# A change to a kernel

A Trainium2 kernel in raw Bass. Each change is traced through the code before it is run; then its result is given, and at the end why.

## The inputs

From the reference program:

~~~python
kernel_name = 'mk_adaln_attn_ffn_d1_seqx_r8_8a01f5'
~~~

The reference program's inputs, by name, type and shape:

~~~text
x: float32 [64, 32, 512]
itok_B_0_15: int32 [64]
itok_B_0_7: int32 [64]
L0_cond_weights: float32 [16, 32, 32]
L0_attn_Wq: float32 [512, 512]
L0_attn_Wk: float32 [128, 512]
L0_attn_Wv: float32 [128, 512]
L0_attn_Wo: float32 [512, 512]
L0_cond2_W: float32 [512, 512]
L0_cond2_Wr: float32 [8, 512]
L0_cond2_A: float32 [8, 16, 512]
L0_cond2_B: float32 [8, 512, 16]
L0_ffn_W: float32 [512, 512]
L0_ffn_bias: float32 [512]
L0_ffn_A: float32 [16, 16, 512]
L0_ffn_Bf: float32 [16, 512, 16]
L0_ffn_coeffs: float32 [16]
L0_ffn_scales: float32 [16]
~~~

## The kernel

This version passes the check below. Parts that the changes do not touch are left out, as marked.

~~~python
from contextlib import ExitStack
import concourse.bass as bass
from concourse import mybir
import numpy as np
P = 128
NSEQ, S, D = 64, 32, 512
SEQ_PER_TILE = P // S
TILES = NSEQ // SEQ_PER_TILE
PAIRS = TILES // 2
SLOTS = 2 * SEQ_PER_TILE
HKV, REP, HD = 8, 4, 16
C = D // P
QKV = D + 2 * HKV * HD
E2, R2 = 8, 16
EF = 16
ROUT = E2 * R2 + E2
FW = ROUT + D
HALF = FW // 2
OUT_A = HALF - ROUT
LANG_BIAS = 5.0
SCALING = 2.0
MASKED = -1.0e30
GATE_STEPS = 13
F32 = mybir.dt.float32
F32R = mybir.dt.float32r
I32 = mybir.dt.int32
U32 = mybir.dt.uint32
ALU = mybir.AluOpType
ACT = mybir.ActivationFunctionType
AX = mybir.AxisListType
K_COS, K_SIN, K_MASK, K_IOTA, K_ID = 0, HD, 2 * HD, 2 * HD + S, 2 * HD + S + E2
K_ALL = K_ID + P
LOOP_FROM, LOOP_TO = 2, PAIRS - 2
def program(nc, x, xT, cond, lang, wcond, wqkv, wo, w2, a2r, b2, wf, af, bf, coeffs, scales, bias, consts, out):
    x_t = x.rearrange("(n b) c f -> n (b c) f", b=SEQ_PER_TILE)
# ... lines 36 to 38 left out
    with ctx:
        def sb(name, shape, dt=F32):
            return ctx.enter_context(nc.sbuf_tensor(name, shape, dt))
        def pb(name, shape):
            return ctx.enter_context(nc.psum_tensor(name, shape, F32))
        def sem(name):
            return ctx.enter_context(nc.semaphore(name))
        def pair_of(name, shape):
            return sb(name + "_hi", shape, F32R), sb(name + "_lo", shape, F32R)
# ... lines 48 to 50 left out
        mask = const[:, K_MASK:K_MASK + S]
        iota = const[:, K_IOTA:K_IOTA + E2]
        ident = const[:, K_ID:K_ID + P]
        cond_sb = sb("cond_sb", [1, NSEQ], I32)
        wqkv_raw = sb("wqkv_raw", [P, C, QKV])
        wqkv_hi, wqkv_lo = pair_of("wqkv", [P, C, QKV])
        wo_raw = sb("wo_raw", [P, C, D])
        wo_hi, wo_lo = pair_of("wo", [P, C, D])
        w2_sb = sb("w2_sb", [P, C, D])
        wf_sb = sb("wf_sb", [P, C, D])
        wfull = sb("wfull", [P, C, D])
        a2r_sb = sb("a2r_sb", [P, C, ROUT])
        b2_sb = sb("b2_sb", [P, C, E2 * R2])
        af_sb = sb("af_sb", [P, 2, D])
        bf_sb = sb("bf_sb", [P, 2, D])
# ... lines 66 to 78 left out
        QT = sb("QT", [P, 2, SEQ_PER_TILE, REP, S])
        Kbd = sb("Kbd", [P, 2, HKV, P])
        Vbd = sb("Vbd", [P, 2, SEQ_PER_TILE, 2, 64])
        v_dram = nc.dram_tensor("v_scratch", [2, P, P], F32).ap()
# ... lines 83 to 86 left out
        PTs = sb("PTs", [P, 2, 2, P])
        oT_hi, oT_lo = pair_of("oT", [P, REP, 2, SEQ_PER_TILE, S])
        xres = sb("xres", [P, C, 2 * P])
        x1 = sb("x1", [P, C, 2 * P])
        x1_hi, x1_lo = pair_of("x1T", [P, C, 2 * P])
        ids = sb("ids", [P, 2], I32)
        lbias = sb("lbias", [P, E2])
        logits = sb("logits", [P, E2])
        top8 = sb("top8", [P, E2])
        idx8 = sb("idx8", [P, E2], U32)
        idxf = sb("idxf", [P, 2])
        gs = sb("gs", [P, 8])
        g_a = sb("g_a", [P, E2])
        gates = sb("gates", [P, E2])
        gh = sb("gh", [P, E2 * R2])
        ghT_hi, ghT_lo = pair_of("ghT", [P, P])
        y = sb("y", [P, 2, D])
        b_mix = pb("b_mix", [P, 512])
        b_qkv = pb("b_qkv", [P, 1024])
        b_out0 = pb("b_out0", [P, 512])
        b_out1 = pb("b_out1", [P, 512])
        b_s = pb("b_s", [P, 512])
        b_pt = pb("b_pt", [P, 512])
        b_o = pb("b_o", [P, 512])
        b_out = [b_out0, b_out1]
        names = """const_in cond_in wqkv_in wo_in prep_in bias_in zeroed wqkv_h wqkv_l wo_h wo_l
            scaled wprod wfull_sb fused_sb fused_h fused_l a2r_h a2r_l
            mixed hT_h hT_l q_done kv_done rope_terms roped v_out qT kT qT_sb kT_sb
            scored masked maxed shifted expd summed inverted normed pT pT_sb pv oT_h oT_l
            wo_done x1_sum x1_h x1_l fin gate_steps gate_exp gated ghT ghT_h ghT_l fin2 y_sb
            xres_in ids_in sp_passed"""
        sm = {n: sem(n) for n in names.split()}
# ... lines 119 to 124 left out
        def steps(engine, body):
            for i in range(-2, LOOP_FROM):
                body(i, i)
            with engine.Fori(LOOP_FROM, LOOP_TO) as i:
                body(i, LOOP_FROM)
            for i in range(LOOP_TO, PAIRS + 2):
                body(i, i)
        def pair(k):
            return 0 <= k < PAIRS
        block = ctx.enter_context(nc.Block())
        @block.sync
        def _(sp):
# ... lines 137 to 140 left out
            def settled():
                sp.wait_ge(sm["cond_in"], 16)
            def load_x(n, t):
                settled()
                sp.dma_start(xt[:, t, :], x_t[2 * n + t]).then_inc(x_in[t], 16)
                for b in range(SEQ_PER_TILE):
                    at = 8 * n + 4 * t + b
                    which = sp.value_load(cond_sb[0:1, bass.ds(at, 1)], min_val=0, max_val=15)
                    sp.dma_start(wbd[S * b:S * b + S, t, S * b:S * b + S],
                                 wcond[bass.ds(which, 1)].rearrange("a c d -> (a c) d")).then_inc(w_in[t], 16)
            def spread_v(t):
                src = v_dram[t].rearrange("(k b) (h g d) -> k (b h) g d", b=SEQ_PER_TILE, h=2, g=4)
                for g in range(4):
                    dst = Vbd[S * g:S * g + S, t, :, :, HD * g:HD * g + HD]
                    sp.dma_start(dst.rearrange("p b h d -> p (b h) d"), src[:, :, g, :]).then_inc(v_in[t], 16)
            def passed():
                sp.sem_inc(sm["sp_passed"], 1)
            def v_to_dram(n, k, t):
                sp.wait_ge(sm["v_out"], 2 * n + t + 1)
                if k > 0:
                    passed()
                    sp.wait_ge(v_in[t], 64 * n)
                sp.dma_start(v_dram[t].rearrange("(k b) c -> b k c", b=SEQ_PER_TILE),
                             vst[:, t, :]).then_inc(v_scr[t], 16)
            def spread_k(n, k, t):
                sp.wait_ge(sm["kT_sb"], 2 * n + t + 1)
                for g in range(HKV):
                    r = slice(HD * g, HD * g + HD)
                    sp.dma_start(Kbd[r, t, g, :], kst[r, t, :]).then_inc(k_in[t], 16)
            def body(i, k):
                if pair(k + 2):
                    if k > -2:
                        sp.wait_ge(sm["mixed"], 2 * (i + 1) + 1)
                    load_x(i + 2, 0)
                if pair(k - 1):
                    if k > 1:
                        sp.wait_ge(sm["gated"], 2 * (i - 2) + 2)
                    settled()
                    sp.dma_start(ids[:, :], lang[i - 1]).then_inc(sm["ids_in"], 16)
                if pair(k):
                    sp.wait_ge(v_scr[1], 16 * (i + 1))
                    if k > 0:
                        passed()
                        sp.wait_ge(sm["pv"], 8 * i)
                    spread_v(1)
                if pair(k - 2):
                    sp.wait_ge(sm["y_sb"], 2 * (2 * (i - 2) + 2))
                    settled()
                    sp.dma_start(out_t[2 * (i - 2) + 1], y[:, 1, :]).then_inc(stored[1], 16)
                if pair(k + 1):
                    v_to_dram(i + 1, k + 1, 0)
                if pair(k + 2):
                    if k > -2:
                        sp.wait_ge(sm["mixed"], 2 * (i + 1) + 2)
                    load_x(i + 2, 1)
                if pair(k + 1):
                    spread_k(i + 1, k + 1, 0)
                if pair(k):
                    if k > 0:
                        sp.wait_ge(sm["x1_sum"], 2 * (i - 1) + 2)
                    settled()
                    sp.dma_start(xres[:, :, :], xT_p[:, :, bass.ds(i * (2 * P), 2 * P)]).then_inc(sm["xres_in"], 16)
                if pair(k + 1):
                    sp.wait_ge(v_scr[0], 16 * (i + 2))
                    if k >= 0:
                        passed()
                        sp.wait_ge(sm["pv"], 8 * i + 4)
                    spread_v(0)
                    v_to_dram(i + 1, k + 1, 1)
                if pair(k - 1):
                    sp.wait_ge(sm["y_sb"], 2 * (2 * (i - 1) + 1))
                    settled()
                    sp.dma_start(out_t[2 * (i - 1)], y[:, 0, :]).then_inc(stored[0], 16)
                if pair(k + 1):
                    spread_k(i + 1, k + 1, 1)
# ... lines 216 to 220 left out
        def _(pool):
            nc.gpsimd.memset(wbd[:, :, :], 0.0).then_inc(sm["zeroed"], 1)
            nc.gpsimd.memset(Kbd[:, :, :, :], 0.0).then_inc(sm["zeroed"], 1)
            nc.gpsimd.memset(Vbd[:, :, :, :, :], 0.0).then_inc(sm["zeroed"], 1)
            def subtract(dst, full, high, signal):
                nc.gpsimd.tensor_tensor(dst, full, high.bitcast(F32), ALU.subtract).then_inc(signal, 1)
            def shift(i, s):
                pool.wait_ge(sm["maxed"], 8 * i + s + 1)
                m = rowmax[:, s % 2, :].unsqueeze(2).broadcast_to([P, HKV, S])
                nc.gpsimd.tensor_tensor(att[:, s % 4], att[:, s % 4], m, ALU.subtract).then_inc(sm["shifted"], 1)
            def normalise(i, s):
                pool.wait_ge(sm["inverted"], 8 * i + s + 1)
                r = rowinv[:, s % 2, :].unsqueeze(2).broadcast_to([P, HKV, S])
                nc.gpsimd.tensor_tensor(att[:, s % 4], att[:, s % 4], r, ALU.mult).then_inc(sm["normed"], 1)
            def rope_sum(n, t):
                pool.wait_ge(sm["rope_terms"], 3 * (2 * n + t) + 3)
                nc.gpsimd.tensor_tensor(qk[:, :, :], rope_cos[:, :, :], rope_sin[:, :, :],
                                        ALU.add).then_inc(sm["roped"], 1)
            def x1_low(p, h):
                pool.wait_ge(sm["x1_h"], 2 * p + h + 1)
                subtract(x1_lo[:, 2 * h:2 * h + 2, :], x1[:, 2 * h:2 * h + 2, :],
                         x1_hi[:, 2 * h:2 * h + 2, :], sm["x1_l"])
            def fused_low(m):
                pool.wait_ge(sm["fused_h"], m + 1)
                if m < C:
                    subtract(fw_lo[:, m, ROUT:FW], fused[:, m % 2, :], fw_hi[:, m, ROUT:FW], sm["fused_l"])
                else:
                    subtract(bc_lo[:, :], fused[:, m % 2, :], bc_hi[:, :], sm["fused_l"])
            def body(i, k):
                for s in range(SLOTS):
                    if pair(k):
                        shift(i, s)
                    if s == 2 and pair(k + 1):
                        rope_sum(i + 1, 0)
                    if s == 7 and pair(k + 1):
                        rope_sum(i + 1, 1)
                    if s == 3 and pair(k - 1):
                        x1_low(i - 1, 0)
                    if pair(k):
                        normalise(i, s)
                    if s == 3 and pair(k - 1):
                        x1_low(i - 1, 1)
                    if k == 0 and s == 0:
                        pool.wait_ge(sm["wo_h"], 1)
                        subtract(wo_lo[:, :, :], wo_raw[:, :, :], wo_hi[:, :, :], sm["wo_l"])
                        pool.wait_ge(sm["a2r_h"], 1)
                        subtract(fw_lo[:, :, 0:ROUT], a2r_sb[:, :, :], fw_hi[:, :, 0:ROUT], sm["a2r_l"])
                    if k == 0 and 4 <= s:
                        fused_low(s - 4)
                if k == 0:
                    fused_low(C)
            steps(pool, body)
        @block.scalar
        def _(act):
# ... lines 275 to 277 left out
            for dst, src in ((af_sb[:, :, :], af), (bf_sb[:, :, :], bf), (wf_sb[:, :, :], wf),
                             (w2_sb[:, :, :], w2), (b2_sb[:, :, :], b2), (a2r_sb[:, :, :], a2r),
                             (cw[:, 0, :], coeffs), (cw[:, 1, :], scales)):
                act.dma_start(dst, src).then_inc(sm["prep_in"], 16)
            act.dma_start(bias_sb[:, :], bias.rearrange("(a n) -> a n", a=1).broadcast_to([P, D])
                          ).then_inc(sm["bias_in"], 16)
            act.wait_ge(sm["wqkv_in"], 32)
            for c in range(C):
                nc.scalar.copy(wqkv_hi[:, c, :], wqkv_raw[:, c, :]).then_inc(sm["wqkv_h"], 1)
            def mix_high(n, t):
                act.wait_ge(sm["mixed"], 2 * n + t + 1)
                nc.scalar.copy(hT_hi[:, t].rearrange("p c n -> p (c n)"), b_mix[:, :]).then_inc(sm["hT_h"], 1)
            def value_copy(n, k, t):
                act.wait_ge(sm["kv_done"], 2 * n + t + 1)
                if k > 0:
                    act.wait_ge(v_scr[t], 16 * n)
                nc.scalar.copy(vst[:, t, :], b_qkv[:, D + P:D + 2 * P]).then_inc(sm["v_out"], 1)
            def qk_copy(n, k, t):
                act.wait_ge(sm["qT"], 2 * n + t + 1)
                src = b_qkv[:, 0:D].rearrange("p (r b s) -> p b r s", r=REP, b=SEQ_PER_TILE)
                nc.scalar.copy(QT[:, t], src).then_inc(sm["qT_sb"], 1)
                act.wait_ge(sm["kT"], 2 * n + t + 1)
                if k > 0:
                    act.wait_ge(k_in[t], 128 * n)
                nc.scalar.copy(kst[:, t, :], b_qkv[:, D:D + P]).then_inc(sm["kT_sb"], 1)
            def probs_T_copy(i, k, s):
                act.wait_ge(sm["pT"], 8 * i + s + 1)
                if k > 0 or s >= 2:
                    act.wait_ge(sm["pv"], 8 * i + s - 1)
                nc.scalar.copy(PTs[:, s % 2].rearrange("p h n -> p (h n)"), b_pt[:, 0:2 * P]).then_inc(sm["pT_sb"], 1)
            def exps(i, s):
                act.wait_ge(sm["shifted"], 8 * i + s + 1)
                nc.scalar.activation(att[:, s % 4], att[:, s % 4], ACT.Exp,
                                     scale=float(HD) ** -0.5).then_inc(sm["expd"], 1)
            def o_high(i, t):
                act.wait_ge(sm["pv"], 8 * i + 4 * t + 4)
                src = b_o[:, :].rearrange("p (b r s) -> p r b s", b=SEQ_PER_TILE, r=REP)
                nc.scalar.copy(oT_hi[:, :, t], src).then_inc(sm["oT_h"], 1)
            def x1_high(p, h):
                act.wait_ge(sm["x1_sum"], 2 * p + h + 1)
                nc.scalar.copy(x1_hi[:, 2 * h:2 * h + 2, :], x1[:, 2 * h:2 * h + 2, :]).then_inc(sm["x1_h"], 1)
            def gate_exp(p, t):
                act.wait_ge(sm["gate_steps"], GATE_STEPS * (2 * p + t) + 4)
                nc.scalar.activation(gs[:, 1:2], gs[:, 0:1], ACT.Exp).then_inc(sm["gate_exp"], 1)
            def gh_high(p, t):
                act.wait_ge(sm["ghT"], 2 * p + t + 1)
                nc.scalar.copy(ghT_hi[:, :], b_mix[:, 0:P]).then_inc(sm["ghT_h"], 1)
            def fused_high(m):
                act.wait_ge(sm["fused_sb"], 2 * m + 2 if m < C else 2 * C + 1)
                dst = fw_hi[:, m, ROUT:FW] if m < C else bc_hi[:, :]
                nc.scalar.copy(dst, fused[:, m % 2, :]).then_inc(sm["fused_h"], 1)
            def body(i, k):
                for s in range(SLOTS):
                    if s == 6 and pair(k):
                        o_high(i, 0)
                    if s < 2:
                        if pair(k - 1):
                            probs_T_copy(i - 1, k - 1, SLOTS - 2 + s)
                    elif pair(k):
                        probs_T_copy(i, k, s - 2)
                    if s == 1 and pair(k - 1):
                        o_high(i - 1, 1)
                    if s == 2 and pair(k + 1):
                        mix_high(i + 1, 1)
                    if s == 3 and pair(k + 1):
                        qk_copy(i + 1, k + 1, 0)
                    if s == 3 and pair(k - 1):
                        x1_high(i - 1, 0)
                    if pair(k):
                        exps(i, s)
                    if s == 0 and pair(k - 2):
                        gate_exp(i - 2, 1)
                        gh_high(i - 2, 1)
                    if s == 1 and pair(k + 1):
                        value_copy(i + 1, k + 1, 0)
                    if s == 3 and pair(k - 1):
                        x1_high(i - 1, 1)
                    if s == 5 and pair(k - 1):
                        gate_exp(i - 1, 0)
                    if s == 6:
                        if pair(k + 1):
                            value_copy(i + 1, k + 1, 1)
                        if pair(k - 1):
                            gh_high(i - 1, 0)
                    if s == 7 and pair(k + 2):
                        mix_high(i + 2, 0)
                    if s == 7 and pair(k + 1):
                        qk_copy(i + 1, k + 1, 1)
                    if s == 0 and k == 0:
                        act.wait_ge(sm["wo_in"], 16)
                        nc.scalar.copy(wo_hi[:, :, :], wo_raw[:, :, :]).then_inc(sm["wo_h"], 1)
                        act.wait_ge(sm["prep_in"], 16 * 8)
                        nc.scalar.copy(fw_hi[:, :, 0:ROUT], a2r_sb[:, :, :]).then_inc(sm["a2r_h"], 1)
                    if k == 0 and 4 <= s:
                        fused_high(s - 4)
                if k == 0:
                    fused_high(C)
            steps(act, body)
        @block.vector
        def _(dve):
            def low(dst, full, high, signal):
                nc.vector.tensor_tensor(dst, full, high.bitcast(F32), ALU.subtract).then_inc(signal, 1)
            def mix_low(n, t):
                dve.wait_ge(sm["hT_h"], 2 * n + t + 1)
                low(hT_lo[:, t].rearrange("p c n -> p (c n)"), b_mix[:, :],
                    hT_hi[:, t].rearrange("p c n -> p (c n)"), sm["hT_l"])
            def rope_products(n, k, t):
                dve.wait_ge(sm["q_done"], 2 * n + t + 1)
                dve.wait_ge(sm["v_out"], 2 * n + t + 1)
                if k > 0 or t > 0:
                    dve.wait_ge(sm["roped"], 2 * n + t)
                heads = (D + P) // HD
                q = b_qkv[:, 0:D + P].rearrange("p (h d) -> p h d", d=HD)
                c_out = rope_cos[:, :, :].rearrange("p c (h d) -> p (c h) d", d=HD)
                s_out = rope_sin[:, :, :].rearrange("p c (h d) -> p (c h) d", d=HD)
                half = HD // 2
                nc.vector.tensor_tensor(c_out, q, cos.unsqueeze(1).broadcast_to([P, heads, HD]),
                                        ALU.mult).then_inc(sm["rope_terms"], 1)
                for lo, hi in ((0, half), (half, 0)):
                    nc.vector.tensor_tensor(s_out[:, :, lo:lo + half], q[:, :, hi:hi + half],
                                            sin[:, lo:lo + half].unsqueeze(1).broadcast_to([P, heads, half]),
                                            ALU.mult).then_inc(sm["rope_terms"], 1)
            def mask_and_max(i, k, s):
                dve.wait_ge(sm["scored"], 8 * i + s + 1)
                m = mask.unsqueeze(1).broadcast_to([P, HKV, S])
                nc.vector.tensor_tensor(att[:, s % 4], b_s[:, 0:HKV * S].rearrange("p (g k) -> p g k", g=HKV), m,
                                        ALU.add).then_inc(sm["masked"], 1)
                dve.wait_ge(sm["masked"], 8 * i + s + 1)
                nc.vector.tensor_reduce(rowmax[:, s % 2, :], att[:, s % 4], AX.X, ALU.max).then_inc(sm["maxed"], 1)
            def row_sums(i, s):
                dve.wait_ge(sm["expd"], 8 * i + s + 1)
                nc.vector.tensor_reduce(rowsum[:, s % 2, :], att[:, s % 4], AX.X, ALU.add).then_inc(sm["summed"], 1)
                dve.wait_ge(sm["summed"], 8 * i + s + 1)
                nc.vector.reciprocal(rowinv[:, s % 2, :], rowsum[:, s % 2, :]).then_inc(sm["inverted"], 1)
            def o_low(i, t):
                dve.wait_ge(sm["oT_h"], 2 * i + t + 1)
                src = b_o[:, :].rearrange("p (b r s) -> p r b s", b=SEQ_PER_TILE, r=REP)
                low(oT_lo[:, :, t], src, oT_hi[:, :, t], sm["oT_l"])
            def add_residual(p, h):
                dve.wait_ge(sm["wo_done"], 2 * p + h + 1)
                dve.wait_ge(sm["xres_in"], 16 * (p + 1))
                nc.vector.tensor_tensor(x1[:, 2 * h:2 * h + 2, :], b_out[h][:, :].rearrange("p (c n) -> p c n", c=2),
                                        xres[:, 2 * h:2 * h + 2, :], ALU.add).then_inc(sm["x1_sum"], 1)
            def gating(p, t):
                done = [GATE_STEPS * (2 * p + t)]
                def step(instruction):
                    done[0] = done[0] + 1
                    instruction.then_inc(sm["gate_steps"], 1)
                    dve.wait_ge(sm["gate_steps"], done[0])
                dve.wait_ge(sm["ids_in"], 16 * (p + 1))
                step(nc.vector.tensor_scalar(lbias[:, :], iota, ids[:, t:t + 1], LANG_BIAS, ALU.is_equal, ALU.mult))
                dve.wait_ge(sm["fin"], 2 * p + t + 1)
                step(nc.vector.tensor_tensor(logits[:, :], b_out0[:, E2 * R2:ROUT], lbias[:, :], ALU.add))
                nc.vector.tensor_copy(gs[:, 6:7], logits[:, 0:1])
                step(nc.vector.max(top8[:, :], logits[:, :]))
                nc.vector.tensor_tensor(gs[:, 0:1], top8[:, 1:2], top8[:, 0:1],
                                        ALU.subtract).then_inc(sm["gate_steps"], 1)
                done[0] = done[0] + 1
                step(nc.vector.max_index(idx8[:, :], top8[:, :], logits[:, :]))
                step(nc.vector.tensor_copy(idxf[:, :], idx8[:, 0:2]))
                dve.wait_ge(sm["gate_exp"], 2 * p + t + 1)
                step(nc.vector.tensor_scalar(gs[:, 2:3], gs[:, 1:2], 1.0, None, ALU.add))
                step(nc.vector.reciprocal(gs[:, 3:4], gs[:, 2:3]))
                nc.vector.tensor_scalar(gs[:, 4:5], gs[:, 3:4], SCALING, None, ALU.mult).then_inc(sm["gate_steps"], 1)
                done[0] = done[0] + 1
                step(nc.vector.tensor_scalar(gs[:, 5:6], gs[:, 3:4], gs[:, 1:2], SCALING, ALU.mult, ALU.mult))
                nc.vector.tensor_scalar(g_a[:, :], iota, idxf[:, 0:1], gs[:, 4:5], ALU.is_equal,
                                        ALU.mult).then_inc(sm["gate_steps"], 1)
                done[0] = done[0] + 1
                step(nc.vector.tensor_scalar(top8[:, :], iota, idxf[:, 1:2], gs[:, 5:6], ALU.is_equal, ALU.mult))
                step(nc.vector.tensor_tensor(gates[:, :], g_a[:, :], top8[:, :], ALU.add))
                nc.vector.tensor_tensor(gh[:, :].rearrange("p (e r) -> p e r", e=E2),
                                        b_out0[:, 0:E2 * R2].rearrange("p (e r) -> p e r", e=E2),
                                        gates[:, :].unsqueeze(2).broadcast_to([P, E2, R2]),
                                        ALU.mult).then_inc(sm["gated"], 1)
            def gh_low(p, t):
                dve.wait_ge(sm["ghT_h"], 2 * p + t + 1)
                low(ghT_lo[:, :], b_mix[:, 0:P], ghT_hi[:, :], sm["ghT_l"])
            def finish(p, k, t):
                dve.wait_ge(sm["fin2"], 2 * p + t + 1)
                if k > 0:
                    dve.wait_ge(stored[t], 16 * p)
                nc.vector.tensor_tensor(y[:, t, 0:OUT_A], b_out0[:, ROUT:HALF], bias_sb[:, 0:OUT_A],
                                        ALU.add).then_inc(sm["y_sb"], 1)
                nc.vector.tensor_tensor(y[:, t, OUT_A:D], b_out1[:, 0:HALF], bias_sb[:, OUT_A:D],
                                        ALU.add).then_inc(sm["y_sb"], 1)
            def full_weight(m):
                dve.wait_ge(sm["wprod"], m + 1)
                nc.vector.tensor_tensor(wfull[:, m, :], b_out[m % 2][:, :], wf_sb[:, m, :],
                                        ALU.add).then_inc(sm["wfull_sb"], 1)
            def fused_weight(m):
                dve.wait_ge(sm["wprod"], C + m + 1)
                if m >= 2:
                    dve.wait_ge(sm["fused_l"], m - 1)
                nc.vector.tensor_copy(fused[:, m % 2, :], b_out[m % 2][:, :]).then_inc(sm["fused_sb"], 1)
                if m < C:
                    dve.wait_ge(sm["fused_sb"], 2 * m + 1)
                    block_m = fused[:, m % 2, P * m:P * m + P]
                    nc.vector.tensor_tensor(block_m, block_m, ident, ALU.add).then_inc(sm["fused_sb"], 1)
            def body(i, k):
                for s in range(SLOTS):
                    if s == 7 and pair(k - 1):
                        finish(i - 1, k - 1, 0)
                    if pair(k):
                        mask_and_max(i, k, s)
                    if s == 0 and pair(k - 2):
                        gating(i - 2, 1)
                    if s == 1 and pair(k - 1):
                        o_low(i - 1, 1)
                    if s == 2 and pair(k + 1):
                        rope_products(i + 1, k + 1, 0)
                    if s == 3 and pair(k + 1):
                        mix_low(i + 1, 1)
                    if s == 3 and pair(k - 1):
                        add_residual(i - 1, 0)
                    if s == 6 and pair(k):
                        o_low(i, 0)
                    if s == 7 and pair(k + 1):
                        rope_products(i + 1, k + 1, 1)
                    if pair(k):
                        row_sums(i, s)
                    if s == 0 and pair(k - 2):
                        gh_low(i - 2, 1)
                    if s == 1 and pair(k - 2):
                        finish(i - 2, k - 2, 1)
                    if s == 3 and pair(k - 1):
                        add_residual(i - 1, 1)
                    if s == 5 and pair(k - 1):
                        gating(i - 1, 0)
                    if s == 6 and pair(k - 1):
                        gh_low(i - 1, 0)
                    if s == 7 and pair(k + 2):
                        mix_low(i + 2, 0)
                    if k == 0 and s == 0:
                        dve.wait_ge(sm["prep_in"], 16 * 8)
                        nc.vector.tensor_tensor(cw[:, 2, :], cw[:, 0, :], cw[:, 1, :], ALU.mult).then_inc(sm["scaled"], 1)
                        dve.wait_ge(sm["scaled"], 1)
                        for e in range(2):
                            nc.vector.tensor_scalar(bf_sb[:, e, :], bf_sb[:, e, :], cw[:, 2, e:e + 1], None,
                                                    ALU.mult).then_inc(sm["scaled"], 1)
                    if k == 0 and s in (1, 2):
                        full_weight(2 * s - 2)
                        full_weight(2 * s - 1)
                    if k == 0 and s == 3:
                        fused_weight(0)
                    if k == 0 and s >= 4:
                        fused_weight(s - 3)
# ... lines 525 to 531 left out
        def _(pe):
            def split_product(dst, chunks, first=True, final=True):
                for c, (sh, sl, mh, ml) in enumerate(chunks):
                    for n, (a, b) in enumerate(((sh, mh), (sh, ml), (sl, mh))):
                        last = nc.tensor.matmul(dst, a, b, start=(first and c == 0 and n == 0),
                                                stop=(final and c == len(chunks) - 1 and n == 2))
                return last
            def mix(n, t):
                pe.wait_ge(x_in[t], 16 * (n + 1))
                pe.wait_ge(w_in[t], 64 * (n + 1))
                for c in range(C):
                    last = nc.tensor.matmul(b_mix[:, P * c:P * c + P], xt[:, t, P * c:P * c + P], wbd[:, t, :],
                                            start=True, stop=True)
                last.then_inc(sm["mixed"], 1)
            def project_q(n, k, t, part):
                if part == 0:
                    pe.wait_ge(sm["hT_l"], 2 * n + t + 1)
                    if k > 0 or t > 0:
                        pe.wait_ge(sm["qT_sb"], 2 * n + t)
                chunks = [(hT_hi[:, t, c], hT_lo[:, t, c], wqkv_hi[:, c, 0:D], wqkv_lo[:, c, 0:D])
                          for c in (2 * part, 2 * part + 1)]
                last = split_product(b_qkv[:, 0:D], chunks, part == 0, part == 1)
                if part == 1:
                    last.then_inc(sm["q_done"], 1)
            def project_kv(n, k, t):
                if k > 0 or t > 0:
                    pe.wait_ge(sm["kT_sb"], 2 * n + t)
                split_product(b_qkv[:, D:QKV], [(hT_hi[:, t, c], hT_lo[:, t, c], wqkv_hi[:, c, D:QKV],
                                                 wqkv_lo[:, c, D:QKV]) for c in range(C)]).then_inc(sm["kv_done"], 1)
            def transpose_qk(n, t):
                pe.wait_ge(sm["roped"], 2 * n + t + 1)
                for r in range(REP):
                    last = nc.tensor.transpose(b_qkv[:, P * r:P * r + P], qk[:, r, :], ident)
                last.then_inc(sm["qT"], 1)
                pe.wait_ge(sm["v_out"], 2 * n + t + 1)
                nc.tensor.transpose(b_qkv[:, D:D + P], qk[:, REP, :], ident).then_inc(sm["kT"], 1)
            def scores(i, k, s):
                t, b = s // SEQ_PER_TILE, s % SEQ_PER_TILE
                if b == 0:
                    pe.wait_ge(k_in[t], 128 * (i + 1))
                    pe.wait_ge(sm["qT_sb"], 2 * i + t + 1)
                if k > 0 or s > 0:
                    pe.wait_ge(sm["masked"], 8 * i + s)
                nc.tensor.matmul(b_s[:, 0:HKV * S], QT[:, t, b].rearrange("p r s -> p (r s)"),
                                 Kbd[:, t, :, S * b:S * b + S], start=True, stop=True).then_inc(sm["scored"], 1)
            def probs_T(i, k, s):
                pe.wait_ge(sm["normed"], 8 * i + s + 1)
                if k > 0 or s > 0:
                    pe.wait_ge(sm["pT_sb"], 8 * i + s)
                for h in range(2):
                    last = nc.tensor.transpose(b_pt[:, P * h:P * h + P],
                                               att[:, s % 4, 4 * h:4 * h + 4].rearrange("p g k -> p (g k)"), ident)
                last.then_inc(sm["pT"], 1)
            def values(i, k, s):
                t, b = s // SEQ_PER_TILE, s % SEQ_PER_TILE
                pe.wait_ge(sm["pT_sb"], 8 * i + s + 1)
                if b == 0:
                    pe.wait_ge(v_in[t], 64 * (i + 1))
                    if k > 0 or t > 0:
                        pe.wait_ge(sm["oT_l"], 2 * i + t)
                for h in range(2):
                    last = nc.tensor.matmul(b_o[64 * h:64 * h + 64, P * b:P * b + P], Vbd[:, t, b, h, :],
                                            PTs[:, s % 2, h, :], start=True, stop=True)
                last.then_inc(sm["pv"], 1)
            def output_projection(p, k, h):
                if h == 0:
                    if k > 0:
                        pe.wait_ge(sm["y_sb"], 4 * p)
                    else:
                        pe.wait_ge(sm["fused_sb"], 2 * C + 1)
                        pe.wait_ge(sm["wo_l"], 1)
                    pe.wait_ge(sm["oT_l"], 2 * p + 2)
                for c in (2 * h, 2 * h + 1):
                    o = [(wo_hi[:, r, P * c:P * c + P], wo_lo[:, r, P * c:P * c + P],
                          oT_hi[:, r].rearrange("p t b s -> p (t b s)"), oT_lo[:, r].rearrange("p t b s -> p (t b s)"))
                         for r in range(REP)]
                    last = split_product(b_out[h][:, 256 * (c % 2):256 * (c % 2) + 256], o)
                last.then_inc(sm["wo_done"], 1)
            def output_layers(p, k, t, part):
                if part == 0 and t == 0:
                    pe.wait_ge(sm["x1_l"], 2 * p + 2)
                    if k == 0:
                        pe.wait_ge(sm["fused_l"], C + 1)
                        pe.wait_ge(sm["a2r_l"], 1)
                if part == 0 and t == 1:
                    pe.wait_ge(sm["y_sb"], 2 * (2 * p + 1))
                for c in (2 * part, 2 * part + 1):
                    tok = slice(P * t, P * t + P)
                    for n, (a, b) in enumerate(((x1_hi, fw_hi), (x1_hi, fw_lo), (x1_lo, fw_hi))):
                        for h in range(2):
                            last = nc.tensor.matmul(b_out[h][:, 0:HALF], a[:, c, tok], b[:, c, HALF * h:HALF * h + HALF],
                                                    start=(c == 0 and n == 0), stop=(c == C - 1 and n == 2))
                if part == 1:
                    last.then_inc(sm["fin"], 1)
            def transpose_gated(p, t):
                pe.wait_ge(sm["gated"], 2 * p + t + 1)
                nc.tensor.transpose(b_mix[:, 0:P], gh[:, :], ident).then_inc(sm["ghT"], 1)
            def add_experts(p, t):
                pe.wait_ge(sm["ghT_l"], 2 * p + t + 1)
                for n, (a, b) in enumerate(((ghT_hi, bc_hi), (ghT_hi, bc_lo), (ghT_lo, bc_hi))):
                    nc.tensor.matmul(b_out0[:, ROUT:HALF], a[:, :], b[:, 0:OUT_A], start=False, stop=(n == 2),
                                     skip_group_check=True)
                    last = nc.tensor.matmul(b_out1[:, 0:HALF], a[:, :], b[:, OUT_A:D], start=False, stop=(n == 2),
                                            skip_group_check=True)
                last.then_inc(sm["fin2"], 1)
            def update_product(m):
                if m == 0:
                    pe.wait_ge(sm["prep_in"], 16 * 8)
                    pe.wait_ge(sm["scaled"], 3)
                if m >= 2:
                    pe.wait_ge(sm["wfull_sb"], m - 1)
                for e in range(2):
                    last = nc.tensor.matmul(b_out[m % 2][:, :], af_sb[:, e, P * m:P * m + P], bf_sb[:, e, :],
                                            start=(e == 0), stop=(e == 1))
                last.then_inc(sm["wprod"], 1)
            def fused_product(m):
                pe.wait_ge(sm["wfull_sb"], C)
                if m >= 2:
                    pe.wait_ge(sm["fused_sb"], 2 * (m - 2) + 1)
                for c in range(C):
                    left = w2_sb[:, c, P * m:P * m + P] if m < C else b2_sb[:, c, :]
                    last = nc.tensor.matmul(b_out[m % 2][:, :], left, wfull[:, c, :], start=(c == 0), stop=(c == C - 1))
                last.then_inc(sm["wprod"], 1)
            def body(i, k):
                a_next, a_after, w_now, w_tail = pair(k + 1), pair(k + 2), pair(k - 1), pair(k - 2)
                for s in range(SLOTS):
                    if pair(k):
                        scores(i, k, s)
                    late = pair(k - 1) if s < 2 else pair(k)
                    before = (i - 1, k - 1, SLOTS - 2 + s) if s < 2 else (i, k, s - 2)
                    if late:
                        probs_T(*before)
                    if s == 0:
                        if a_next:
                            project_q(i + 1, k + 1, 0, 0)
                            project_q(i + 1, k + 1, 0, 1)
                        if w_tail:
                            transpose_gated(i - 2, 1)
                    if s == 1:
                        if late:
                            values(*before)
                        if a_next:
                            project_kv(i + 1, k + 1, 0)
                        if w_tail:
                            add_experts(i - 2, 1)
                        if a_next:
                            if w_tail:
                                pe.wait_ge(sm["ghT_l"], 2 * (i - 2) + 2)
                            mix(i + 1, 1)
                        if k == 0:
                            update_product(0)
                            update_product(1)
                    if s == 2:
                        if w_now:
                            output_projection(i - 1, k - 1, 0)
                        if k == 0:
                            update_product(2)
                            update_product(3)
                    if s == 3:
                        if a_next:
                            transpose_qk(i + 1, 0)
                        if w_now:
                            output_projection(i - 1, k - 1, 1)
                        if k == 0:
                            fused_product(0)
                    if s == 4:
                        if a_next:
                            project_q(i + 1, k + 1, 1, 0)
                        if w_now:
                            output_layers(i - 1, k - 1, 0, 0)
                        if k == 0:
                            fused_product(1)
                    if s == 5:
                        if w_now:
                            output_layers(i - 1, k - 1, 0, 1)
                        if a_next:
                            project_q(i + 1, k + 1, 1, 1)
                        if k == 0:
                            fused_product(2)
                    if s == 6:
                        if a_next:
                            project_kv(i + 1, k + 1, 1)
                        if w_now:
                            transpose_gated(i - 1, 0)
                        if k == 0:
                            fused_product(3)
                    if s == 7:
                        if a_after:
                            if w_now:
                                pe.wait_ge(sm["ghT_l"], 2 * (i - 1) + 1)
                            mix(i + 2, 0)
                        if w_now:
                            output_layers(i - 1, k - 1, 1, 0)
                            output_layers(i - 1, k - 1, 1, 1)
                        if k == 0:
                            fused_product(4)
                    if late and s != 1:
                        values(*before)
                    if s == 6 and w_now:
                        add_experts(i - 1, 0)
                    if s == 7 and a_next:
                        transpose_qk(i + 1, 1)
            pe.wait_ge(sm["const_in"], 16)
            pe.wait_ge(sm["wqkv_l"], C)
            steps(pe, body)
_OUT = (NSEQ, S, D)
def kernel(x, itok_B_0_15, itok_B_0_7, L0_cond_weights, L0_attn_Wq, L0_attn_Wk, L0_attn_Wv, L0_attn_Wo,
           L0_cond2_W, L0_cond2_Wr, L0_cond2_A, L0_cond2_B, L0_ffn_W, L0_ffn_bias, L0_ffn_A, L0_ffn_Bf,
           L0_ffn_coeffs, L0_ffn_scales):
    import concourse.bacc as _bacc
    from concourse.bass_utils import run_bass_kernel_spmd as _run
    def chunked(w, n=C):
        return np.ascontiguousarray(np.asarray(w).reshape(n, P, -1).transpose(1, 0, 2))
    x = np.ascontiguousarray(x)
    q_rows = np.asarray(L0_attn_Wq).reshape(HKV, REP, HD, D).transpose(1, 0, 2, 3).reshape(D, D)
    qkv_rows = np.concatenate([q_rows, np.asarray(L0_attn_Wk), np.asarray(L0_attn_Wv)], 0)
    o_cols = np.asarray(L0_attn_Wo).reshape(D, HKV, REP, HD).transpose(2, 1, 3, 0).reshape(D, D)
    a2 = np.asarray(L0_cond2_A).reshape(E2 * R2, D)
    a2r = np.concatenate([a2, np.asarray(L0_cond2_Wr)], 0).T
    b2 = np.asarray(L0_cond2_B).transpose(1, 0, 2).reshape(D, E2 * R2)
    bf = np.asarray(L0_ffn_Bf).transpose(0, 2, 1).reshape(EF * 16, D)
    lang = np.asarray(itok_B_0_7).reshape(PAIRS, 2, SEQ_PER_TILE, 1)
    lang = np.broadcast_to(lang, (PAIRS, 2, SEQ_PER_TILE, S)).reshape(PAIRS, 2, P).transpose(0, 2, 1)
    inv = (1.0 / 10000.0 ** (np.arange(0, HD, 2, dtype=np.float32) / np.float32(HD))).astype(np.float32)
    ang = np.outer(np.arange(S, dtype=np.float32), inv)
    c, s_ = np.cos(ang), np.sin(ang)
    consts = np.zeros((P, K_ALL), np.float32)
    consts[:, K_COS:K_COS + HD] = np.tile(np.concatenate([c, c], 1), (SEQ_PER_TILE, 1))
    consts[:, K_SIN:K_SIN + HD] = np.tile(np.concatenate([-s_, s_], 1), (SEQ_PER_TILE, 1))
    consts[:, K_MASK:K_MASK + S] = np.tile(np.triu(np.full((S, S), MASKED, np.float32), 1), (REP, 1))
    consts[:, K_IOTA:K_IOTA + E2] = np.arange(E2)
    consts[:, K_ID:K_ID + P] = np.eye(P)
    given = {
# ... lines 765 to 784 left out
    for name, a in given.items():
        arrays[f"{name}_dram"] = a
        args[name] = nc.dram_tensor(f"{name}_dram", a.shape, mybir.dt.from_np(a.dtype), kind="ExternalInput").ap()
    out = nc.dram_tensor("out_dram", _OUT, F32, kind="ExternalOutput").ap()
# ... lines 789 to 792 left out
~~~

## The check

Each version is built for the chip and then run in the instruction-level simulator with its race detector on. The run must end, and the outputs must be finite and agree with the reference within bounds. A version can fail by a data race, a semaphore race, a deadlock, NaN or inf, wrong values, a read of memory that it has not written, or a refusal by the build. The simulator fills memory that was never written with NaN and refuses most reads of bytes that still belong to an earlier tile.

## Change 1, to the kernel above

~~~diff
--- before.py
+++ after.py
@@ -20,7 +20,7 @@
 LANG_BIAS = 5.0
 SCALING = 2.0
 MASKED = -1.0e30
-GATE_STEPS = 13
+GATE_STEPS = 11
 F32 = mybir.dt.float32
 F32R = mybir.dt.float32r
 I32 = mybir.dt.int32
@@ -96,7 +96,8 @@
         idx8 = sb("idx8", [P, E2], U32)
         idxf = sb("idxf", [P, 2])
         gs = sb("gs", [P, 8])
-        g_a = sb("g_a", [P, E2])
+        first = sb("first", [P, E2])
+        second = sb("second", [P, E2])
         gates = sb("gates", [P, E2])
         gh = sb("gh", [P, E2 * R2])
         ghT_hi, ghT_lo = pair_of("ghT", [P, P])
@@ -335,8 +336,8 @@
                             probs_T_copy(i - 1, k - 1, SLOTS - 2 + s)
                     elif pair(k):
                         probs_T_copy(i, k, s - 2)
-                    if s == 1 and pair(k - 1):
-                        o_high(i - 1, 1)
+                    if s == 1 and pair(k - 2):
+                        gh_high(i - 2, 1)
                     if s == 2 and pair(k + 1):
                         mix_high(i + 1, 1)
                     if s == 3 and pair(k + 1):
@@ -347,7 +348,8 @@
                         exps(i, s)
                     if s == 0 and pair(k - 2):
                         gate_exp(i - 2, 1)
-                        gh_high(i - 2, 1)
+                    if s == 1 and pair(k - 1):
+                        o_high(i - 1, 1)
                     if s == 1 and pair(k + 1):
                         value_copy(i + 1, k + 1, 0)
                     if s == 3 and pair(k - 1):
@@ -420,9 +422,11 @@
                                         xres[:, 2 * h:2 * h + 2, :], ALU.add).then_inc(sm["x1_sum"], 1)
             def gating(p, t):
                 done = [GATE_STEPS * (2 * p + t)]
-                def step(instruction):
+                def count(instruction):
                     done[0] = done[0] + 1
                     instruction.then_inc(sm["gate_steps"], 1)
+                def step(instruction):
+                    count(instruction)
                     dve.wait_ge(sm["gate_steps"], done[0])
                 dve.wait_ge(sm["ids_in"], 16 * (p + 1))
                 step(nc.vector.tensor_scalar(lbias[:, :], iota, ids[:, t:t + 1], LANG_BIAS, ALU.is_equal, ALU.mult))
@@ -430,26 +434,19 @@
                 step(nc.vector.tensor_tensor(logits[:, :], b_out0[:, E2 * R2:ROUT], lbias[:, :], ALU.add))
                 nc.vector.tensor_copy(gs[:, 6:7], logits[:, 0:1])
                 step(nc.vector.max(top8[:, :], logits[:, :]))
-                nc.vector.tensor_tensor(gs[:, 0:1], top8[:, 1:2], top8[:, 0:1],
-                                        ALU.subtract).then_inc(sm["gate_steps"], 1)
-                done[0] = done[0] + 1
+                count(nc.vector.tensor_tensor(gs[:, 0:1], top8[:, 1:2], top8[:, 0:1], ALU.subtract))
                 step(nc.vector.max_index(idx8[:, :], top8[:, :], logits[:, :]))
                 step(nc.vector.tensor_copy(idxf[:, :], idx8[:, 0:2]))
+                count(nc.vector.tensor_scalar(first[:, :], iota, idxf[:, 0:1], None, ALU.is_equal))
                 dve.wait_ge(sm["gate_exp"], 2 * p + t + 1)
-                step(nc.vector.tensor_scalar(gs[:, 2:3], gs[:, 1:2], 1.0, None, ALU.add))
-                step(nc.vector.reciprocal(gs[:, 3:4], gs[:, 2:3]))
-                nc.vector.tensor_scalar(gs[:, 4:5], gs[:, 3:4], SCALING, None, ALU.mult).then_inc(sm["gate_steps"], 1)
-                done[0] = done[0] + 1
-                step(nc.vector.tensor_scalar(gs[:, 5:6], gs[:, 3:4], gs[:, 1:2], SCALING, ALU.mult, ALU.mult))
-                nc.vector.tensor_scalar(g_a[:, :], iota, idxf[:, 0:1], gs[:, 4:5], ALU.is_equal,
-                                        ALU.mult).then_inc(sm["gate_steps"], 1)
-                done[0] = done[0] + 1
-                step(nc.vector.tensor_scalar(top8[:, :], iota, idxf[:, 1:2], gs[:, 5:6], ALU.is_equal, ALU.mult))
-                step(nc.vector.tensor_tensor(gates[:, :], g_a[:, :], top8[:, :], ALU.add))
-                nc.vector.tensor_tensor(gh[:, :].rearrange("p (e r) -> p e r", e=E2),
-                                        b_out0[:, 0:E2 * R2].rearrange("p (e r) -> p e r", e=E2),
-                                        gates[:, :].unsqueeze(2).broadcast_to([P, E2, R2]),
-                                        ALU.mult).then_inc(sm["gated"], 1)
+                count(nc.vector.tensor_scalar(gs[:, 2:3], gs[:, 1:2], 1.0 / SCALING, 1.0 / SCALING, ALU.mult, ALU.add))
+                step(nc.vector.tensor_scalar(second[:, :], iota, idxf[:, 1:2], gs[:, 1:2], ALU.is_equal, ALU.mult))
+                count(nc.vector.reciprocal(gs[:, 3:4], gs[:, 2:3]))
+                step(nc.vector.tensor_tensor(gates[:, :], first[:, :], second[:, :], ALU.add))
+                nc.vector.scalar_tensor_tensor(out=gh[:, :].rearrange("p (e r) -> p e r", e=E2),
+                                               in0=b_out0[:, 0:E2 * R2].rearrange("p (e r) -> p e r", e=E2),
+                                               scalar=gs[:, 3:4], in1=gates[:, :].unsqueeze(2).broadcast_to([P, E2, R2]),
+                                               op0=ALU.mult, op1=ALU.mult).then_inc(sm["gated"], 1)
             def gh_low(p, t):
                 dve.wait_ge(sm["ghT_h"], 2 * p + t + 1)
                 low(ghT_lo[:, :], b_mix[:, 0:P], ghT_hi[:, :], sm["ghT_l"])
@@ -476,12 +473,14 @@
                     nc.vector.tensor_tensor(block_m, block_m, ident, ALU.add).then_inc(sm["fused_sb"], 1)
             def body(i, k):
                 for s in range(SLOTS):
+                    if pair(k):
+                        mask_and_max(i, k, s)
                     if s == 7 and pair(k - 1):
                         finish(i - 1, k - 1, 0)
-                    if pair(k):
-                        mask_and_max(i, k, s)
                     if s == 0 and pair(k - 2):
                         gating(i - 2, 1)
+                    if s == 1 and pair(k - 2):
+                        gh_low(i - 2, 1)
                     if s == 1 and pair(k - 1):
                         o_low(i - 1, 1)
                     if s == 2 and pair(k + 1):
@@ -496,8 +495,6 @@
                         rope_products(i + 1, k + 1, 1)
                     if pair(k):
                         row_sums(i, s)
-                    if s == 0 and pair(k - 2):
-                        gh_low(i - 2, 1)
                     if s == 1 and pair(k - 2):
                         finish(i - 2, k - 2, 1)
                     if s == 3 and pair(k - 1):
@@ -593,24 +590,24 @@
                     last = nc.tensor.matmul(b_o[64 * h:64 * h + 64, P * b:P * b + P], Vbd[:, t, b, h, :],
                                             PTs[:, s % 2, h, :], start=True, stop=True)
                 last.then_inc(sm["pv"], 1)
-            def output_projection(p, k, h):
-                if h == 0:
+            def output_projection(p, k, c):
+                if c == 0:
                     if k > 0:
                         pe.wait_ge(sm["y_sb"], 4 * p)
                     else:
                         pe.wait_ge(sm["fused_sb"], 2 * C + 1)
                         pe.wait_ge(sm["wo_l"], 1)
                     pe.wait_ge(sm["oT_l"], 2 * p + 2)
-                for c in (2 * h, 2 * h + 1):
-                    o = [(wo_hi[:, r, P * c:P * c + P], wo_lo[:, r, P * c:P * c + P],
-                          oT_hi[:, r].rearrange("p t b s -> p (t b s)"), oT_lo[:, r].rearrange("p t b s -> p (t b s)"))
-                         for r in range(REP)]
-                    last = split_product(b_out[h][:, 256 * (c % 2):256 * (c % 2) + 256], o)
-                last.then_inc(sm["wo_done"], 1)
+                o = [(wo_hi[:, r, P * c:P * c + P], wo_lo[:, r, P * c:P * c + P],
+                      oT_hi[:, r].rearrange("p t b s -> p (t b s)"), oT_lo[:, r].rearrange("p t b s -> p (t b s)"))
+                     for r in range(REP)]
+                last = split_product(b_out[c // 2][:, 256 * (c % 2):256 * (c % 2) + 256], o)
+                if c % 2:
+                    last.then_inc(sm["wo_done"], 1)
             def output_layers(p, k, t, part):
-                if part == 0 and t == 0:
-                    pe.wait_ge(sm["x1_l"], 2 * p + 2)
-                    if k == 0:
+                if t == 0:
+                    pe.wait_ge(sm["x1_l"], 2 * p + part + 1)
+                    if part == 0 and k == 0:
                         pe.wait_ge(sm["fused_l"], C + 1)
                         pe.wait_ge(sm["a2r_l"], 1)
                 if part == 0 and t == 1:
@@ -665,13 +662,13 @@
                         if a_next:
                             project_q(i + 1, k + 1, 0, 0)
                             project_q(i + 1, k + 1, 0, 1)
+                    if s == 1:
                         if w_tail:
                             transpose_gated(i - 2, 1)
-                    if s == 1:
+                        if a_next:
+                            project_kv(i + 1, k + 1, 0)
                         if late:
                             values(*before)
-                        if a_next:
-                            project_kv(i + 1, k + 1, 0)
                         if w_tail:
                             add_experts(i - 2, 1)
                         if a_next:
@@ -684,14 +681,17 @@
                     if s == 2:
                         if w_now:
                             output_projection(i - 1, k - 1, 0)
+                            output_projection(i - 1, k - 1, 1)
                         if k == 0:
                             update_product(2)
                             update_product(3)
                     if s == 3:
+                        if w_now:
+                            output_projection(i - 1, k - 1, 2)
                         if a_next:
                             transpose_qk(i + 1, 0)
                         if w_now:
-                            output_projection(i - 1, k - 1, 1)
+                            output_projection(i - 1, k - 1, 3)
                         if k == 0:
                             fused_product(0)
                     if s == 4:
@@ -711,24 +711,28 @@
                     if s == 6:
                         if a_next:
                             project_kv(i + 1, k + 1, 1)
+                        if late:
+                            values(*before)
                         if w_now:
                             transpose_gated(i - 1, 0)
                         if k == 0:
                             fused_product(3)
                     if s == 7:
+                        if w_now:
+                            add_experts(i - 1, 0)
                         if a_after:
                             if w_now:
                                 pe.wait_ge(sm["ghT_l"], 2 * (i - 1) + 1)
                             mix(i + 2, 0)
+                        if late:
+                            values(*before)
                         if w_now:
                             output_layers(i - 1, k - 1, 1, 0)
                             output_layers(i - 1, k - 1, 1, 1)
                         if k == 0:
                             fused_product(4)
-                    if late and s != 1:
+                    if late and s not in (1, 6, 7):
                         values(*before)
-                    if s == 6 and w_now:
-                        add_experts(i - 1, 0)
                     if s == 7 and a_next:
                         transpose_qk(i + 1, 1)
             pe.wait_ge(sm["const_in"], 16)
~~~

### Trace

1. The hunks, in order.
 - `GATE_STEPS` goes from 13 to 11 (semaphore `gate_steps`, its wait on ACT).
 - `g_a` becomes `first` and `second`, both [128, 8] fp32 in SBUF.
 - ACT: `gh_high(i - 2, 1)` moves from s=0 to s=1, before `exps`. `o_high(i - 1, 1)` moves after `exps` at s=1.
 - DVE `gating`: a new `count` helper, reordered arithmetic in `gs`, and one `scalar_tensor_tensor` writing `gh` from `b_out0`.
 - DVE body: `mask_and_max` goes before `finish(…, 0)`, and `gh_low(i - 2, 1)` moves to s=1.
 - PE: `output_projection` runs per chunk c, with `wo_done` after odd c. `output_layers` waits on `x1_l` per part, writing `b_out0` and `b_out1`.
 - PE body: `transpose_gated(i - 2, 1)` moves to s=1 and `project_kv` before `values`. Projection chunks are spread over s=2 and s=3. `values` moves at s=6 and s=7, and `add_experts(i - 1, 0)` moves to s=7.

2. Does the count of gating increments match 11? lbias 1, logits 2, max 3, difference 4, max_index 5, idxf 6, `first` 7, gs[2] 8, `second` 9, reciprocal 10, `gates` 11. The copy to gs[6] is uncounted, as before. ACT waits for base + 4, which is the difference that writes gs[0]. The constant fits.

3. Are the DVE reads after writes inside `gating` waited for? The Trainium skill's VectorE page says DRAIN does not make such a read safe. `first` reads idxf after the wait for 6. gs[2] and `second` read gs[1] after `gate_exp`. The reciprocal reads gs[2] (increment 8) after the wait for 9. `gates` reads `first` (7) and `second` (9) after that same wait. The final instruction reads gs[3] (10) and `gates` (11) after the wait for 11. All are covered.

4. Is the arithmetic equal? With e = gs[1], gs[2] = 0.5e + 0.5 and gs[3] = 2/(1+e). `gates` is onehot1 + e·onehot2. The product gives 2/(1+e) and 2e/(1+e), the old weights with SCALING 2.0.

5. Are the new operands legal? `scalar_tensor_tensor` has one PSUM tensor, `b_out0[:, 0:128]`, and one SBUF tensor with an SBUF [P,1] scalar; at most one tensor input comes from PSUM. `second` takes two pointer scalars, both fp32. Both names are written before they are read.

6. Can the s=1 order block? PE issues scores(i,1), probs_T(i-1,7), transpose_gated(i-2,1), project_kv, values(i-1,7), add_experts. The transpose needs `gated` from DVE s=0, which needs `gate_exp` on ACT after exps(i,0), which needs maxed(i,0), issued before gating. ACT s=1 copies pT(i-1,7), then runs gh_high. DVE runs mask(1), gh_low, then o_low. o_high needs values(i-1,7), which needs only the pT copy, `v_in[1]` and earlier work. No cycle appears.

7. Is `b_mix` safe at s=1? Before transpose_gated, PE has waited for `hT_l` in project_q and for `gated`, which DVE signals after mix_low(i+1,0). mix(i+1,1) then waits for `ghT_l` 2(i-2)+2, which follows `ghT_h`. Closed.

8. Can s=6 and s=7 block? At s=6, values(i,4) needs oT_l 2i+1. That comes from DVE s=6 and ACT `o_high(i, 0)`, which wait for pv 8i+4, given at PE s=5. Then transpose_gated(i-1,0) feeds gh_high and gh_low at the end of s=6. add_experts at s=7 finds its `ghT_l`. DVE finish follows mask(7), whose scores(7) PE issued first. output_layers t=1 waits for `y_sb` afterwards. Nothing waits on a later item.

9. Does the chunked projection keep its banks apart? c=0,1 write `b_out0`, with wo_done 2p+1. c=2,3 write `b_out1`, with wo_done 2p+2. add_residual(p,0) may read `b_out0` while PE writes `b_out1`, a different bank. Each chunk is a complete group when the next `start` clears bits.

10. What does part 0 of output_layers now overwrite? The wait is `pe.wait_ge(sm["x1_l"], 2 * p + part + 1)`, so part 0 waits for 2p+1, where it waited for 2p+2. Its operands are x1 chunks 0 and 1, which are ready. But its loop has `for h in range(2)` and writes `b_out[h][:, 0:HALF]`, so with HALF = (136+512)/2 = 324 it writes `b_out1` columns 0 to 323 as well. `add_residual(p, 1)` reads all 512 columns of `b_out1`.

11. Does x1_l = 2p+1 imply that this read is finished? Take i=1, p=0: x1_l ≥ 1. Pool gives it in x1_low(0,0), after x1_high(0,0), after x1_sum ≥ 1, which is add_residual(0,0). On DVE at s=3, add_residual(0,0) comes before row_sums(1,3) and add_residual(0,1) after it. On Pool, x1_low(0,0) even precedes normalise(1,3). The increment therefore says nothing of the second residual.

12. Does another PE wait before output_layers(0,·,0,0) at s=4 order it?
 - scores(1,4) waits for masked ≥ 8·1+4 = 12, given by mask(1,3) at the top of DVE s=3, and for `k_in[1]` and qT_sb ≥ 4, which are earlier.
 - probs_T(1,2) waits for normed ≥ 11 and pT_sb ≥ 10, both about slots 1 and 2.
 - project_q(2,1,0) waits for hT_l ≥ 6, from mix_low(2,1) at DVE s=3 before both residuals, and for qT_sb ≥ 5.
 - The k == 0 waits `fused_l` ≥ 5 and `a2r_l` ≥ 1 come from the previous body.
 - values(1,2) at s=4 follows output_layers.
 None follows add_residual(0,1).

13. Is this the same on other trips? A middle trip i=10, p=9 has x1_l ≥ 19 and the same DVE order; at i=PAIRS, p=PAIRS-1, scores and project_q vanish and even fewer waits remain. PE's write to `b_out1` and DVE's read of it are unordered on every trip. By the Trainium skill's PSUM page, two engines on one bank and quadrant at once are a collision. The first matmul with `start` also overwrites sums that the residual still needs.

14. Weighing: gating, the reorderings and the projection split hold. The weakened `x1_l` wait leaves an unordered PE write against a DVE read of `b_out1`, first at i=1, s=4. A race detector should report it before any output is compared; wrong values would be its later symptom. The forecast is a data race.

Verdict before the run: it fails with a data race (chance of passing: 4 in 100).

### Result

The version failed with a data race.

~~~text
PsumBankConflict: PSUM bank conflict (core 0): PE WRITE(b_out1) and the earlier DVE READ(b_out1) both use PSUM bank 4, partitions 0-31, and nothing orders them: the earlier instruction is DVE instruction #93 and engine PE is only synchronized with DVE instructions through #90.
Prior Instruction I-1965 : DVE TensorTensor wait:S[xres_in]>=16 out=[dt.float32@x1_set+512:[[1024, 128], [1, 512]]] in=[dt.float32@b_out1_set:[[512, 128], [1, 512]], dt.float32@xres_set+512:[[1024, 128], [1, 512]]] op=AluOpType.add  update:S[x1_sum]++1
Current Instruction I-3073 :  PE Matmult out=[dt.float32@b_out1_set:[[512, 128], [1, 324]]] in=[dt.float32r@fw_hi_set+324:[[2592, 128], [1, 324]], dt.float32r@x1T_hi_set:[[1024, 128], [1, 128]]] start_tensor_calc=True stop_tensor_calc=False tile_size=(128, 128) tile_position=(0, 0) 
~~~

## Trying a fix

Steps 10 to 12 found this. I-1965, DVE #93, is add_residual(0, 1) reading `b_out1`; I-3073 is part 0's first h = 1 matmul, with PE synchronized only through #90. Part 0 needs `x1_sum` at 2p + 2; its operands still need only the first `x1_l`.

~~~diff
--- before.py
+++ after.py
@@ -607,4 +607,6 @@
             def output_layers(p, k, t, part):
                 if t == 0:
+                    if part == 0:
+                        pe.wait_ge(sm["x1_sum"], 2 * p + 2)
                     pe.wait_ge(sm["x1_l"], 2 * p + part + 1)
                     if part == 0 and k == 0:
~~~

`x1_sum` at 2p + 2 is signalled by the second residual add itself, so both bank reads precede the overwriting matmuls. The per-part `x1_l` wait stays and covers each part's operands. All `x1_sum` increments come from DVE in order, so later ones should not race. The second add needs only `wo_done` from PE at s = 3, so no cycle appears. The remaining risk is a fault in the reordered gating or slots that this one hid. Chance of passing: 90 in 100.

The patched version passed the check.

The run confirms that the pair is now ordered; the patched version was not run on a chip. The patch cures the fault and gives up only the start of part 0 before the second add. A wait before the first h = 1 matmul would free the first h = 0 one. "The second add needs only `wo_done` from PE" is too narrow: DVE reaches it after `row_sums(i, 3)`, which also needs `scores(i, 3)`.

## Why change 1 failed

The deciding rule is in the Trainium skill's PSUM page: accesses by two engines to one bank and quadrant need ordering. Before the change, `x1_l` at 2p + 2 gave it through the chain `x1_sum`, `x1_h`, `x1_l` of the second half. By that page a chip can raise `PSUM_COLLISION` or return wrong read data; the read could also see overwritten sums.

The trace in hindsight. Steps 10 to 12 decided it: the write to both banks, the meaning of `x1_l` at 2p + 1, and the search for another ordering wait. These hold.

Step 13's example is false. NSEQ = 64 and SEQ_PER_TILE = 4 give TILES = 16 and PAIRS = 8, so p ends at 7 and i at 9; there is no trip i = 10 with p = 9. A real middle trip is i = 4, p = 3, where part 0 waits for `x1_l` at 7. The order of the two residuals is the same there, so the step's conclusion stands.

The message settles step 12's claim for p = 0. The patched version keeps the moves of steps 6 to 9 and passes, so the simulator found no deadlock or other race in them together; no run tested one alone.

To carry over. When a wait is split so that a consumer starts on part of its input, check also which PSUM banks that first part writes, and whether the weaker wait, or another wait before the write, still follows the last access to each one by another engine.
